# A change to a kernel

A Trainium2 kernel in raw Bass. Each change is traced through the code before it is run; then its result is given, and at the end why.

## The inputs

From the reference program:

~~~python
kernel_name = 'mk_perceiver_d2_seqx_r4_37ab73'
~~~

The reference program's inputs, by name, type and shape:

~~~text
x: float32 [16, 64, 256]
ctx_1024: float32 [16, 1024, 256]
mask_1x1xSxS2_bk0: bool [1, 1, 64, 1024]
L0_xattn_Wq: float32 [256, 256]
L0_xattn_bq: float32 [256]
L0_xattn_Wk: float32 [256, 256]
L0_xattn_bk: float32 [256]
L0_xattn_Wv: float32 [256, 256]
L0_xattn_bv: float32 [256]
L0_xattn_Wo: float32 [256, 256]
L0_xattn_bo: float32 [256]
L0_attn_Wq: float32 [1024, 256]
L0_attn_Wk: float32 [1024, 256]
L0_attn_Wv: float32 [1024, 256]
L0_attn_Wo: float32 [256, 1024]
L0_attn_q_gamma: float32 [64]
L0_attn_q_beta: float32 [64]
L0_attn_k_gamma: float32 [64]
L0_attn_k_beta: float32 [64]
L0_ffn_weights: float32 [256, 256]
L0_ffn_scale: float32 [256]
L0_ffn_bias: float32 [256]
L1_xattn_Wq: float32 [256, 256]
L1_xattn_bq: float32 [256]
L1_xattn_Wk: float32 [256, 256]
L1_xattn_bk: float32 [256]
L1_xattn_Wv: float32 [256, 256]
L1_xattn_bv: float32 [256]
L1_xattn_Wo: float32 [256, 256]
L1_xattn_bo: float32 [256]
L1_attn_ln1_g: float32 [256]
L1_attn_ln1_b: float32 [256]
L1_attn_ln2_g: float32 [256]
L1_attn_ln2_b: float32 [256]
L1_attn_rms_in_w: float32 [256]
L1_attn_Wq: float32 [256, 256]
L1_attn_Wk: float32 [256, 256]
L1_attn_Wv: float32 [256, 512]
L1_attn_conv_q_w: float32 [256, 4]
L1_attn_conv_k_w: float32 [256, 4]
L1_attn_conv_v_w: float32 [512, 4]
L1_attn_Wa: float32 [256, 4]
L1_attn_dt_bias: float32 [4]
L1_attn_A_log: float32 [4]
L1_attn_Wb: float32 [256, 4]
L1_attn_Wg: float32 [256, 512]
L1_attn_o_norm_w: float32 [128]
L1_attn_Wo: float32 [512, 256]
L1_attn_W2: float32 [256, 256]
L1_attn_b2: float32 [256]
L1_ffn_W1: float32 [8, 256, 1024]
L1_ffn_b1: float32 [8, 1024]
L1_ffn_W2: float32 [8, 1024, 256]
L1_ffn_b2: float32 [8, 256]
L1_ffn_Wr: float32 [256, 8]
L1_ffn_br: float32 [8]
~~~

## The kernel

This version passes the check below. Parts that the changes do not touch are left out, as marked.

~~~python
import concourse.bass as bass
from concourse import mybir
from contextlib import ExitStack, contextmanager
import numpy as np
F32 = mybir.dt.float32
BF16 = mybir.dt.bfloat16
U8 = mybir.dt.uint8
U32 = mybir.dt.uint32
ALU = mybir.AluOpType
ACT = mybir.ActivationFunctionType
AXX = mybir.AxisListType.X
P = 128
B, S, D = 16, 64, 256
SK = 1024
N = B * S
NT = N // P
KC = D // P
# ... lines 18 to 68 left out
def ln_sems(sem, tag):
    s = Names()
    s.stats, s.mv, s.veps, s.std, s.rstd, s.xn, s.tp, s.xt = (
        sem(f"{tag}_{n}") for n in ("stats", "meanvar", "vareps", "std", "rstd", "normed", "transposed", "xt"))
    return s
def ln_vector(dve, c, s, src, dst, w):
# ... lines 75 to 84 left out
    for g in range(2):
# ... lines 86 to 89 left out
        for t in range(HT * g, HT * g + HT):
            dve.tensor_scalar(dst[:, t, :], src[:, t, :], w.mv[:, t, 0:1], w.rs[:, t:t + 1],
                              ALU.subtract, ALU.mult).then_inc(s.xn, 1)
# ... lines 93 to 112 left out
def stage_abc(nc, c):
    with stage_semaphores(nc) as ctx:
# ... lines 115 to 121 left out
        xn = sb("xn", [P, NT, D])
# ... lines 123 to 203 left out
        bank = [ctx.enter_context(nc.psum_tensor(f"a_bank{i}", [P, 512], F32)) for i in range(8)]
# ... lines 205 to 210 left out
        A0 = sems("a0_", "stats mv lnv rs xn tp xt")
# ... lines 212 to 219 left out
        NB, NC_, ND = (sems(f"n{s_}_", "stats mv lnv rs xn") for s_ in "bcd")
# ... lines 221 to 225 left out
        def start_of(eng, u):
            return eng.value_load(wst[0:1, bass.ds(u, 1)], min_val=0, max_val=KP - KW)
        @block.sync
        def _(sp):
# ... lines 230 to 240 left out
            def load(b, dst, at, done):
                sp.dma_start(dst, c.d["ctxt"][bass.ds(b, 1), :, bass.ds(at, KW)].rearrange("b (k p) n -> p (b k) n", p=P)
# ... lines 243 to 277 left out
        def _(pool):
# ... lines 279 to 293 left out
            pool.tensor_copy(mw[:, :], madd[:, bass.ds(lo, KW)]).then_inc(z["const"], 1)
# ... lines 295 to 297 left out
            with pool.Fori(0, steps_) as i:
# ... lines 299 to 301 left out
                pool.tensor_copy(qw[:, :, :], qbd[:, :, bass.ds(i % B, 1), :].rearrange("p k b n -> p k (b n)")
                                 ).then_inc(L["qw"], 1)
                pool.tensor_copy(mwl[:, :], madd[:, bass.ds(at, KW)]).then_inc(L["mw"], 1)
# ... lines 305 to 321 left out
            pool.wait_ge(A0["xn"], NT)
# ... lines 323 to 480 left out
        def _(dve):
# ... lines 482 to 487 left out
            def normed(N_, dst, t, rs_count):
                dve.wait_ge(N_["rs"], rs_count)
                dve.tensor_scalar(dst[:, t, :], c.x[:, t, :], w.mv[:, t, 0:1], w.rs[:, t:t + 1],
                                  ALU.subtract, ALU.mult).then_inc(N_["xn"], 1)
# ... lines 492 to 501 left out
            for t in range(4):
                normed(A0, xn, t, 1)
# ... lines 504 to 544 left out
            for t in range(4, 8):
                normed(A0, xn, t, 2)
# ... lines 547 to 562 left out
            with dve.Fori(0, count_of(dve)) as i:
# ... lines 564 to 566 left out
                for j in range(4):
# ... lines 568 to 571 left out
                    dve.tensor_tensor(nms[:, 0, j, :], negmx[:, 0, j, :],
                                      nm[:, bass.ds(b, 1), 2 * j:2 * j + 2].rearrange("p b n -> p (b n)"),
                                      ALU.min).then_inc(L["nm"], 1)
                dve.wait_ge(L["nm"], 4 * i + 4)
                dve.tensor_scalar(nm[:, bass.ds(b, 1), :].rearrange("p b n -> p (b n)"),
                                  nms[:, 0, :, :].rearrange("p j k -> p (j k)"), 1.0, None, ALU.mult).then_inc(L["nmkept"], 1)
                fl = flags[:, bass.ds(u, 1)]
# ... lines 579 to 585 left out
                lb = lacc[:, bass.ds(b, 1), :].rearrange("p b n -> p (b n)")
# ... lines 587 to 591 left out
                ob = oacc[:, bass.ds(b, 1), :, :].rearrange("p b k s -> p (b k) s")
# ... lines 593 to 639 left out
            for b in range(1, B):
# ... lines 641 to 653 left out
                if b > 3 and b % 2 == 0:
                    normed(NB, xn, (b - 4) // 2, (b - 4) // 2 + 1)
# ... lines 656 to 671 left out
            normed(NB, xn, 6, 7)
# ... lines 673 to 683 left out
            for t in range(NT + 2):
# ... lines 685 to 695 left out
                if t > 1:
                    normed(NC_, xn, t - 2, t - 1)
# ... lines 698 to 700 left out
                if t == 0:
                    add(NT - 1, t_bank)
                    normed(NB, xn, 7, 8)
# ... lines 704 to 721 left out
                if t > 2:
                    normed(ND, c.xn, t - 3, t - 2)
            normed(ND, c.xn, NT - 1, NT)
        @block.tensor
        def _(pe):
            for s_ in ("ctfree", "wfree", "nmkept", "folded"):
                pe.sem_inc(L[s_], 1)
# ... lines 729 to 734 left out
            def turn_x(g):
                for k in range(KC):
                    for t in range(4 * g, 4 * g + 4):
                        if k == 0:
                            pe.wait_ge(A0["xn"], t + 1)
                        pe.transpose(bank[2 * g + k][:, (t - 4 * g) * P:(t - 4 * g + 1) * P],
                                     xn[:, t, k * P:(k + 1) * P], c.ident[:, :]).then_inc(A0["tp"], 1)
# ... lines 742 to 812 left out
            with pe.Fori(0, count_of(pe)) as i:
# ... lines 814 to 819 left out
                pe.sem_inc(L["ctfree"], 1)
# ... lines 821 to 834 left out
                pe.sem_inc(L["wfree"], 1)
# ... lines 836 to 865 left out
            def turn_tile(dst, t, done):
                for k in range(KC):
                    m = pe.transpose(dst[:, k * P:(k + 1) * P], xn[:, t, k * P:(k + 1) * P], c.ident[:, :])
# ... lines 869 to 879 left out
            for b in range(1, B):
# ... lines 881 to 911 left out
                else:
                    for t in range(2):
                        pe.wait_ge(NB["xn"], t + 1)
# ... lines 915 to 993 left out
            for t in range(NT + 2):
# ... lines 995 to 1036 left out
                if 0 < t < NT - 1:
                    pe.wait_ge(U["kh"], t + 1)
                    pe.wait_ge(NB["xn"], t + 2)
                    turn_tile(k_banks[1][:, 0:256], t + 1, U["xtp"])
                if t > 1:
                    pe.wait_ge(NC_["xn"], t - 1)
# ... lines 1043 to 1077 left out
    bank = [ctx.enter_context(nc.psum_tensor(f"{tag}_bank{i}", [P, 512], F32)) for i in range(8)] if banks else None
    return sb, sem, sems, bank
def stage_d(nc, c):
    with stage_semaphores(nc) as ctx:
        sb, sem, sems, _ = stage_kit(nc, ctx, "d", banks=False)
        ps = c.ps
        bank = [ps[:, i * 512:(i + 1) * 512] for i in range(8)]
# ... lines 1085 to 1272 left out
        def _(pe):
            def turn_x(t):
                for k in range(KC):
                    m = pe.transpose(m_bank[:, k * P:(k + 1) * P], c.xn[:, t, k * P:(k + 1) * P], c.ident[:, :])
# ... lines 1277 to 1391 left out
def stage_e(nc, c):
    with stage_semaphores(nc) as ctx:
        sb, sem, sems, _ = stage_kit(nc, ctx, "e", banks=False)
        ps = c.ps
        bank = [ps[:, i * 512:(i + 1) * 512] for i in range(8)]
        NB = NT * HG
        w = c.w
        xn, xl, ht = c.xn, c.xl, c.ht
# ... lines 1400 to 1410 left out
        y = xn[:, 0:NT // 2, :].rearrange("p t (a s) -> p (t a) s", s=32)
# ... lines 1412 to 1443 left out
        z = sems("eps proj tap part conv qkv gproj gate gw ab u eb ea re nabs ex den rden zz z2 po lp sp g dec sq ss ssq lrow lrt lsum lss graw rss bk rq2 "
                 "irep lc dabc dbbc kk kq scan dts lT aT lm bdz abd y yout zx x xt0 xt xbd vt bv dl de o osq oss oss2 osd orr ors on "
                 "og ogt ogs enc x1 xs st mv ve sd rs xn xtp xtd f2 b2 gel xout w2b cw w2g fst fmv fve flv frs ftp fxt flg lgs nmr ids")
# ... lines 1447 to 1528 left out
        def _(act):
# ... lines 1530 to 1654 left out
            def gelu(i):
                t = VT[i]
                act.wait_ge(z["b2"], i + 1)
                act.activation(xn[:, t, :], h[:, t, :], ACT.Gelu).then_inc(z["gel"], 1)
# ... lines 1659 to 1687 left out
        def _(dve):
# ... lines 1689 to 1799 left out
            def normed(g):
# ... lines 1801 to 1803 left out
                for t in VT[4 * g:4 * g + 4]:
                    dve.tensor_scalar(xn[:, t, :], x1[:, t, :], w.mv[:, t, 0:1], w.rs[:, t:t + 1], ALU.subtract, ALU.mult
                                      ).then_inc(z["xn"], 1)
# ... lines 1807 to 1810 left out
            def x_out(i):
# ... lines 1812 to 1814 left out
                dve.tensor_tensor(xb[:, t, 0:D], c.x[:, t, :], xn[:, t, :], ALU.add).then_inc(z["xout"], 1)
# ... lines 1816 to 1860 left out
        def _(pe):
# ... lines 1862 to 2015 left out
            def turn_x(i):
                t = VT[i]
                pe.wait_ge(z["xn"], i + 1)
                for k in range(KC):
                    a = pe.transpose(bank[t][:, D + k * P:D + (k + 1) * P], xn[:, t, k * P:(k + 1) * P], c.ident[:, :])
# ... lines 2021 to 2058 left out
def stage_f(nc, c, out):
    with stage_semaphores(nc) as ctx:
        sb, sem, sems, bank = stage_kit(nc, ctx, "f")
# ... lines 2062 to 2064 left out
        xn = c.xn
        w1 = sb("w1", [P, E, KC, F])
        w2 = sb("w2", [P, E, FC, D])
        wr, before, ones, tab, ids = c.f_small
# ... lines 2069 to 2071 left out
        place = tab[:, E + 2 * E * NT:].rearrange("p (s n) -> p s n", s=2)
        lb, sh, ex, cand, hot = (sb(n, [P, NT, E]) for n in "lb sh ex cand hot".split())
        posm, posh = (sb(n, [P, E, NT]) for n in "posm posh".split())
        mx, se, ix = (sb(n, [P, NT]) for n in "mx se ix".split())
        run = sb("run", [P, E * NT])
        cmp_ = sb("cmp", [P, E, NT])
        cnt = sb("cnt", [P, E])
        first = sb("first", [P, E + 1])
        pos = sb("pos", [P, NT])
        posi = sb("posi", [P, NT], U32)
        pick = sb("pick", [P, 2, NT, P])
        ends = sb("ends", [1, E], mybir.dt.int32)
        b2 = sb("b2", [P, E * D])
        xs = sb("xs", [P, 4, WX])
        xsn = sb("xsn", [P, D])
        row = sb("row", [P, 1], U32)
        xts = sb("xts", [P, 2, KC, P])
        hb = sb("hb", [P, FC, P])
        yb = sb("yb", [P, D])
        hy = sb("hy", [P, D])
        z = sems("lb mx sh ex se rse cand ix hot tot rank run cmp cnt zero first posa posb posh pos posi pick xn picked ends scattered "
                 "xs0 xs nrm row rows_out xst xts hid act ypr yb2 yb stored")
        s_w = [sem(f"w{e}") for e in range(E)]
        block = ctx.enter_context(nc.Block())
        of_tile = lambda i: xs[:, bass.ds(i % 4, 1), :].rearrange("p b n -> p (b n)")
        def tiles(eng, body):
            eng.wait_ge(z["ends"], 1)
            at = 0
            for e in range(E):
                end = eng.value_load(ends[0:1, e:e + 1], min_val=e + 1, max_val=MAXT)
                with eng.Fori(at, end) as i:
                    body(e, i)
                at = end
            return at
        @block.sync
        def _(sp):
            for e in range(E):
                if e > 1:
                    sp.wait_ge(s_w[e - 2], 32)
                if e == 2:
                    sp.wait_ge(z["scattered"], 16 * NT)
                    sp.dma_start(xs[:, 2, :], slots[2 * P:3 * P, :]).then_inc(z["xs"], 16)
                    sp.dma_start(xs[:, 0:2, :], slots[0:2 * P, :].rearrange("(b p) d -> p b d", p=P)).then_inc(z["xs0"], 16)
                    sp.wait_ge(z["xs"], 16)
                sp.dma_start(w1[:, e, :, :], c.d["f_w1"][e, :, :].rearrange("(k p) n -> p k n", p=P)).then_inc(s_w[e], 16)
                sp.dma_start(w2[:, e, :, :], c.d["f_w2"][e, :, :].rearrange("(k p) n -> p k n", p=P)).then_inc(s_w[e], 16)
        @block.gpsimd
        def _(pool):
            pool.sem_inc(z["row"], 1)
            pool.dma_start(b2[:, :], c.d["f_b2"].partition_broadcast(P)).then_inc(z["stored"], 16)
            pool.wait_ge(z["rse"], 1)
            pool.wait_ge(z["posi"], 1)
            for t in range(NT):
                pool.indirect_dma_start(slots, bass.IndirectOffsetOnAxis(ap=posi[:, t:t + 1], axis=0),
                                        xb[:, t, :], None).then_inc(z["scattered"], 16)
            pool.wait_ge(z["xs0"], 16)
            def write(e, i):
                pool.wait_ge(z["nrm"], i + 1)
                pool.nop(nofuse=True)
                pool.wait_ge(z["stored"], i * 16 + 16)
                pool.nop(nofuse=True)
                pool.sem_inc(z["rows_out"], 1)
                pool.tensor_copy(row[:, :], of_tile(i)[:, X_ROW:X_ROW + 1].bitcast(U32)).then_inc(z["row"], 1)
                pool.wait_ge(z["row"], i + 2)
                pool.wait_ge(z["yb"], i + 2)
                pool.nop(nofuse=True)
                pool.indirect_dma_start(out, bass.IndirectOffsetOnAxis(ap=row[:, 0:1], axis=0), yb[:, :], None,
                                        bounds_check=N - 1, oob_is_err=False).then_inc(z["stored"], 16)
            end = tiles(pool, write)
            pool.wait_ge(z["stored"], end * 16 + 16)
            pool.nop(nofuse=True)
        @block.scalar
        def _(act):
            def normed(t0, t1):
                for t in range(t0, t1):
                    act.activation(xn[:, t, :], xb[:, t, 0:D], ACT.Identity, scale=xb[:, t, X_RS:X_RS + 1],
                                   bias=xb[:, t, X_NMR:X_NMR + 1]).then_inc(z["xn"], 1)
            normed(0, 2)
            act.wait_ge(z["sh"], 1)
            act.activation(ex[:, :, :], sh[:, :, :], ACT.Exp).then_inc(z["ex"], 1)
# ... lines 2152 to 2162 stand in the diff
                               ).then_inc(z["nrm"], 1)
                act.wait_ge(z["yb"], i + 1)
                act.wait_ge(z["row"], i + 1)
                act.nop(nofuse=True)
                act.dma_start(of_tile(i + 3), slots[bass.ds(i * P + 3 * P, P), :]).then_inc(z["xs"], 16)
            def hidden(e, i):
                for m in range(FC):
                    act.wait_ge(z["hid"], i * FC + (m + 1))
                    act.activation(hb[:, m, :], bank[m % 4][:, 0:P], ACT.Gelu, bias=c.col("f_b1", e * FC + m)
                                   ).then_inc(z["act"], 1)
                next_rows(i)
            end = tiles(act, hidden)
            act.wait_ge(z["xs"], end * 16 + 16)
            act.nop(nofuse=True)
        @block.vector
        def _(dve):
            dve.tensor_tensor(lb[:, :, :], lg[:, :, :], c.row("f_br").unsqueeze(1).to_broadcast([P, NT, E]), ALU.add
                              ).then_inc(z["lb"], 1)
            dve.memset(first[:, 0:1], 0.0).then_inc(z["zero"], 1)
            dve.wait_ge(z["lb"], 1)
            dve.reduce_max(mx[:, :], lb[:, :, :], AXX).then_inc(z["mx"], 1)
            dve.wait_ge(z["mx"], 1)
            dve.tensor_tensor(sh[:, :, :], lb[:, :, :], mx[:, :].unsqueeze(2).to_broadcast([P, NT, E]), ALU.subtract
                              ).then_inc(z["sh"], 1)
            dve.wait_ge(z["sh"], 1)
            dve.scalar_tensor_tensor(cand[:, :, :], sh[:, :, :], 0.0, iota.unsqueeze(1).to_broadcast([P, NT, E]),
                                     ALU.is_ge, ALU.mult).then_inc(z["cand"], 1)
            dve.wait_ge(z["cand"], 1)
            dve.tensor_reduce(ix[:, :], cand[:, :, :], AXX, ALU.min).then_inc(z["ix"], 1)
            dve.wait_ge(z["ix"], 1)
            dve.tensor_tensor(hot[:, :, :], cand[:, :, :], ix[:, :].unsqueeze(2).to_broadcast([P, NT, E]),
                              ALU.is_equal).then_inc(z["hot"], 1)
            dve.wait_ge(z["ex"], 1)
            dve.reduce_sum(se[:, :], ex[:, :, :], AXX).then_inc(z["se"], 1)
            dve.wait_ge(z["se"], 1)
            dve.reciprocal(xb[:, :, X_GATE:X_GATE + 1].rearrange("p t n -> p (t n)"), se[:, :]).then_inc(z["rse"], 1)
            dve.wait_ge(z["tot"], 1)
            dve.tensor_tensor_scan(run[:, :], again, bank[7][:, 0:E * NT], 0.0, ALU.mult, ALU.add).then_inc(z["run"], 1)
            dve.wait_ge(z["run"], 1)
            by_expert = run[:, :].rearrange("p (e t) -> p e t", e=E)
            dve.tensor_tensor(cmp_[:, :, :], by_expert[:, :, NT - 1:NT].to_broadcast([P, E, NT]), over,
                              ALU.is_gt).then_inc(z["cmp"], 1)
            dve.wait_ge(z["rank"], 1)
            dve.tensor_tensor(posm[:, :, :], by_expert, bank[5][:, 0:E * NT].rearrange("p (e t) -> p e t", e=E),
                              ALU.add).then_inc(z["posa"], 1)
            dve.wait_ge(z["cmp"], 1)
            dve.reduce_sum(cnt[:, :], cmp_[:, :, :], AXX).then_inc(z["cnt"], 1)
            dve.wait_ge(z["cnt"], 1)
            dve.wait_ge(z["zero"], 1)
            dve.tensor_tensor_scan(first[:, 1:E + 1], ones[:, 0:E], cnt[:, :], 0.0, ALU.mult, ALU.add).then_inc(z["first"], 1)
            dve.wait_ge(z["first"], 1)
            dve.wait_ge(z["posa"], 1)
            dve.scalar_tensor_tensor(posm[:, :, :], first[:, 0:E].unsqueeze(2).to_broadcast([P, E, NT]), float(P),
                                     posm[:, :, :], ALU.mult, ALU.add).then_inc(z["posb"], 1)
            dve.wait_ge(z["posb"], 1)
            dve.tensor_tensor(posh[:, :, :], posm[:, :, :], hot[:, :, :].rearrange("p t e -> p e t"), ALU.mult).then_inc(z["posh"], 1)
            dve.wait_ge(z["posh"], 1)
            dve.reduce_sum(pos[:, :], posh[:, :, :].rearrange("p e t -> p t e"), AXX).then_inc(z["pos"], 1)
            dve.wait_ge(z["pos"], 1)
            dve.tensor_copy(posi[:, :], pos[:, :]).then_inc(z["posi"], 1)
            for s in range(2):
                for g in range(2):
                    half = slice(4 * g, 4 * g + 4)
# ... lines 2226 to 2244 stand in the diff
                dve.tensor_tensor(hy[:, :], bank[5][:, 0:D], b2[:, e * D:(e + 1) * D], ALU.add).then_inc(z["yb2"], 1)
                dve.wait_ge(z["yb2"], i + 2)
                dve.wait_ge(z["rows_out"], i + 1)
                dve.nop(nofuse=True)
                kept = of_tile(i)
                dve.scalar_tensor_tensor(yb[:, :], hy[:, :], kept[:, X_GATE:X_GATE + 1], kept[:, 0:D], ALU.mult, ALU.add
                                         ).then_inc(z["yb"], 1)
            tiles(dve, out_)
        @block.tensor
        def _(pe):
            warm(pe, c, bank[0][:, 0:P], 16)
            pe.wait_ge(z["hot"], 1)
            by_expert = hot[:, :, :].rearrange("p t e -> p e t")
            pe.matmul(bank[7][:, 0:E * NT].rearrange("p (e t) -> p e t", e=E), ones[:, :], by_expert, start=True, stop=True
                      ).then_inc(z["tot"], 1)
# ... lines 2260 to 2274 stand in the diff
                m.then_inc(z["xst"], 1)
            def tile(e, i):
                pe.wait_ge(z["xts"], i + 1)
                for m in range(FC):
                    pe.wait_ge(z["act"], i * FC + (m + 1))
                    for kk in range(KC):
                        j = pe.matmul(bank[m % 4][:, 0:P], w1[:, e, kk, m * P:(m + 1) * P],
                                      xts[:, bass.ds(i % 2, 1), kk, :].rearrange("p b n -> p (b n)"),
                                      start=(kk == 0), stop=(kk == KC - 1))
                    j.then_inc(z["hid"], 1)
# ... lines 2285 to 2291 stand in the diff
                j.then_inc(z["ypr"], 1)
            def body(e, i):
                pe.wait_ge(s_w[e], 32)
                tile(e, i)
            tiles(pe, body)
def build(nc, d, out):
    ctx = ExitStack()
    with ctx:
        c = Names()
        c.d = d
        c.slots = nc.dram_tensor("slots", ((MAXT + 3) * P, WX), F32, kind="Internal").ap()
        def sb(name, shape, dt=F32):
            return ctx.enter_context(nc.sbuf_tensor(name, shape, dt))
        c.xb = sb("x", [P, NT, WX])
        c.x = c.xb[:, :, 0:D]
        c.xn = sb("xnorm", [P, NT, D])
        c.ident = sb("ident", [P, P])
        c.identb = sb("identb", [P, P], BF16)
        c.eo = sb("evenodd", [P, 2])
        c.cols = sb("cols", [P, NCOLS])
        c.rows = sb("rows", [P, NROWS])
        c.w = Names()
        c.w.st = sb("ln_st", [P, NT, 6])
        c.w.mv = sb("ln_mv", [P, NT, 2])
        c.w.ve = sb("ln_ve", [P, NT])
        c.w.sd = sb("ln_sd", [P, NT])
        c.w.rs = sb("ln_rs", [P, NT])
        c.col = lambda n, i: c.cols[:, COLS[n][0] + i:COLS[n][0] + i + 1]
        c.row = lambda n, i=0, m=None: c.rows[:, ROWS[n][0] + i:ROWS[n][0] + i + (m or ROWS[n][1])]
        c.f_small = [ctx.enter_context(nc.sbuf_tensor(f"f_{n}", shape, dt)) for n, shape, dt in (
            ("wr", [P, KC, E], F32), ("before", [P, P], F32), ("ones", [P, P], F32), ("tab", [P, NTAB_F], F32),
            ("ids", [P, NT], U32))]
        c.lg = sb("logits", [P, NT, E])
        with ExitStack() as held_d:
            def sb_d(name, shape, dt=F32):
                return held_d.enter_context(nc.sbuf_tensor(name, shape, dt))
            c.dk = sb_d("d_k", [P, KC, N])
            c.dv = sb_d("d_v", [P, NT, 2, D])
            c.d_wq, c.d_wo = sb_d("d_wq", [P, KC, D]), sb_d("d_wo", [P, KC, D])
            with ExitStack() as held:
                c.b_weights = [held.enter_context(nc.sbuf_tensor(f"b_{n}", [P, k, m], F32)) for n, k, m in (
                    ("wq", KC, QKV), ("wk", KC, QKV), ("wv", KC, QKV), ("wo", QKV // P, D))]
                stage_abc(nc, c)
            c.ps = held_d.enter_context(nc.psum_tensor("de_ps", [P, 4096], F32))
            c.xl = sb_d("e_xl", [P, NT, D])
            c.ht = sb_d("e_ht", [P, KC, N])
            c.e_wqkv, c.e_wg, c.e_wab = sb_d("e_wqkv", [P, KC, 1024]), sb_d("e_wg", [P, KC, 512]), sb_d("e_wab", [P, KC, 8])
            c.e_wo, c.e_w2 = sb_d("e_wo", [P, HG, D]), sb_d("e_w2", [P, KC, D])
            c.gate = sb_d("e_gate", [P, NT, HG * VD])
            c.e_i2, c.e_i2z, c.e_half = sb_d("e_i2", [P, S]), sb_d("e_i2z", [P, S]), sb_d("e_half", [P, 32])
            c.e_mt = sb_d("e_mt", [P, LEVELS, 32])
            stage_d(nc, c)
            stage_e(nc, c)
        stage_f(nc, c, out)
def kernel(**inputs):
    import numpy as _np
    import concourse.bacc as _bacc
    import ml_dtypes as _ml
    from concourse import mybir as _mybir
    from concourse.bass_utils import run_bass_kernel_spmd as _run
    a = {k: _np.asarray(v) for k, v in inputs.items()}
    col = lambda v: v.reshape(-1, P).T
    mask = _np.ascontiguousarray(a["mask_1x1xSxS2_bk0"][0, 0]).view(_np.uint32)
    cw = _np.concatenate([a["L1_attn_conv_q_w"], a["L1_attn_conv_k_w"], a["L1_attn_conv_v_w"]])
    cols = _np.concatenate(
        [col(a["L0_xattn_bq"]), col(a["L0_xattn_bk"]), col(a["L0_xattn_bv"])]
        + [_np.concatenate([a[n]] * 2).reshape(P, 1) for n in ("L0_attn_q_gamma", "L0_attn_q_beta", "L0_attn_k_gamma",
                                                               "L0_attn_k_beta")]
        + [col(a["L1_xattn_bq"]), col(a["L1_xattn_bk"]), col(a["L1_xattn_bv"]), col(a["L1_attn_ln2_g"]),
           col(a["L1_attn_ln2_b"]), cw.reshape(8, P, 4).transpose(1, 0, 2).reshape(P, 32),
           a["L1_ffn_b1"].reshape(64, P).T], axis=1)
    rows = _np.concatenate([a[n].ravel() for n in (
        "L0_xattn_bo", "L0_ffn_scale", "L0_ffn_bias", "L1_xattn_bo", "L1_attn_ln1_g", "L1_attn_ln1_b",
        "L1_attn_rms_in_w", "L1_attn_b2", "L1_attn_o_norm_w", "L1_attn_dt_bias", "L1_attn_A_log",
        "L1_ffn_br")])
    part = _np.arange(P)
    eye = _np.eye(P, dtype=_np.float32)
    even = (part // HD % 2 == 0)
    i2 = _np.tile(_np.eye(S, dtype=_np.float32), (2, 1))
    s_, t_ = _np.arange(S)[:, None], _np.arange(S)[None, :]
# ... lines 2372 to 2415 left out
~~~

## The check

Each version is built for the chip and then run in the instruction-level simulator with its race detector on. The run must end, and the outputs must be finite and agree with the reference within bounds. A version can fail by a data race, a semaphore race, a deadlock, NaN or inf, wrong values, a read of memory that it has not written, or a refusal by the build. The simulator fills memory that was never written with NaN and refuses most reads of bytes that still belong to an earlier tile.

## Change 1, to the kernel above

~~~diff
--- before.py
+++ after.py
@@ -2152,11 +2152,10 @@
             normed(2, NT)
             act.preload_act_table_set("gelu_and_others")
             act.sem_inc(z["act"], 4)
-            act.sem_inc(z["nrm"], 1)
             act.sem_inc(z["xst"], 1)
             def next_rows(i):
                 act.wait_ge(z["xs"], i * 16 + 16)
-                act.wait_ge(z["xst"], i + 1)
+                act.wait_ge(z["xst"], i + 2)
                 act.nop(nofuse=True)
                 a = of_tile(i + 2)
                 act.activation(xsn[:, :], a[:, 0:D], ACT.Identity, scale=a[:, X_RS:X_RS + 1], bias=a[:, X_NMR:X_NMR + 1]
@@ -2226,19 +2225,19 @@
                     dve.tensor_tensor(pick[:, s, half, :], place[:, s:s + 1, :].to_broadcast([P, 4, P]),
                                       pos[:, half].unsqueeze(2).to_broadcast([P, 4, P]), ALU.is_equal).then_inc(z["pick"], 1)
             dve.tensor_copy(ends[:, :], first[0:1, 1:E + 1]).then_inc(z["ends"], 1)
+            for k in range(KC):
+                dve.wait_ge(z["picked"], 1)
+                m = dve.tensor_copy(xts[:, 0, k, :], bank[4 + 2 * k][:, 0:P])
+            m.then_inc(z["xts"], 1)
+            dve.wait_ge(z["picked"], 2)
+            dve.tensor_copy(xsn[:, :], bank[7][:, 0:D]).then_inc(z["nrm"], 1)
             dve.sem_inc(z["yb"], 1)
-            for s in range(2):
-                dve.wait_ge(z["picked"], s + 1)
-                for k in range(KC):
-                    m = dve.tensor_copy(xts[:, s, k, :], bank[4 + 2 * k + s][:, 0:P])
-                    if s and k == 0:
-                        m.then_inc(z["yb2"], 1)
-                m.then_inc(z["xts"], 1)
+            dve.sem_inc(z["yb2"], 1)
             dve.wait_ge(z["xs0"], 16)
             dve.wait_ge(z["stored"], 16)
             def out_(e, i):
                 dve.wait_ge(z["xst"], i + 2)
-                dve.tensor_scalar(xts[:, bass.ds(i % 2, 1), :, :].rearrange("p b k n -> p (b k n)"), bank[4][:, 0:D],
+                dve.tensor_scalar(xts[:, bass.ds((i + 1) % 2, 1), :, :].rearrange("p b k n -> p (b k n)"), bank[4][:, 0:D],
                                   1.0, None, ALU.mult).then_inc(z["xts"], 1)
                 dve.wait_ge(z["ypr"], i + 1)
                 dve.wait_ge(z["yb"], i + 1)
@@ -2260,15 +2259,19 @@
             pe.matmul(bank[5][:, 0:E * NT].rearrange("p (e t) -> p e t", e=E), before[:, :], by_expert, start=True, stop=True
                       ).then_inc(z["rank"], 1)
             warm(pe, c, bank[0][:, 0:P], 22)
-            for s in range(2):
-                for g in range(2):
-                    pe.wait_ge(z["pick"], 2 * s + g + 1)
-                    pe.wait_ge(z["xn"], 4 * g + 4)
-                    for t in range(4 * g, 4 * g + 4):
-                        for k in range(KC):
-                            m = pe.matmul(bank[4 + 2 * k + s][:, 0:P], xn[:, t, k * P:(k + 1) * P], pick[:, s, t, :],
-                                          start=(t == 0), stop=(t == NT - 1))
-                m.then_inc(z["picked"], 1)
+            for g in range(2):
+                pe.wait_ge(z["pick"], g + 1)
+                pe.wait_ge(z["xn"], 4 * g + 4)
+                for t in range(4 * g, 4 * g + 4):
+                    for k in range(KC):
+                        m = pe.matmul(bank[4 + 2 * k][:, 0:P], xn[:, t, k * P:(k + 1) * P], pick[:, 0, t, :], start=(t == 0),
+                                      stop=(t == NT - 1))
+            m.then_inc(z["picked"], 1)
+            for t in range(NT):
+                if t % 4 == 0:
+                    pe.wait_ge(z["pick"], 3 + t // 4)
+                m = pe.matmul(bank[7][:, 0:D], pick[:, 1, t, :], xn[:, t, :], start=(t == 0), stop=(t == NT - 1))
+            m.then_inc(z["picked"], 1)
             def turn():
                 for k in range(KC):
                     m = pe.transpose(bank[4][:, k * P:(k + 1) * P], xsn[:, k * P:(k + 1) * P], c.ident[:, :])
@@ -2285,7 +2288,7 @@
                 pe.wait_ge(z["yb2"], i + 1)
                 for m in range(FC):
                     if m == 4:
-                        pe.wait_ge(z["nrm"], i + 2)
+                        pe.wait_ge(z["nrm"], i + 1)
                         turn()
                     pe.wait_ge(z["act"], i * FC + (m + 5))
                     j = pe.matmul(bank[5][:, 0:D], hb[:, m, :], w2[:, e, m, :], start=(m == 0), stop=(m == FC - 1))
~~~

### Trace

1. Hunks in order.
 - Scalar queue: `act.sem_inc(z["nrm"], 1)` goes. `next_rows(i)` waits `xst` for `i + 2` instead of `i + 1`.
 - Vector queue, start: `xts` slot 0 is filled from banks 4 and 6. Bank 7 goes to `xsn` with `nrm` +1. `yb2` gets a bare `sem_inc`.
 - `out_`: the `xts` slot becomes `(i + 1) % 2`.
 - Tensor queue, start: the s=0 picks stay in banks 4 and 6. The s=1 pick becomes a row-major product in bank 7 over `0:D`.
 - `tile`: the `nrm` wait becomes `i + 1`.

2. Intended pipeline. Before, tiles 0 and 1 started in `xts`, and trip i turned tile i+2. Now tile 0 starts in `xts[:,0]` and tile 1 starts in `xsn`, and trip i turns tile i+1. `next_rows(i)` still normalises `of_tile(i + 2)`, which turn(i+1) consumes. So tile i+1 goes to slot `(i + 1) % 2`, and `tile` reads `bass.ds(i % 2, 1)`: tile 1 reads slot 1, written by out_(0); tile 2 reads slot 0, written by out_(1). The indices agree.

3. Is the new product the right matrix? `pe.matmul(bank[7][:, 0:D], pick[:, 1, t, :], xn[:, t, :], ...)` contracts over the 128 tokens of t. The stationary operand is tokens × 128 slots and the moving one tokens × 256, so the output is 128 slots × 256 features in fp32, 1 KiB of a 2 KiB bank. The old form gave features × slots, and the transpose by `c.ident` restores that layout. `start` at t=0 and `stop` at t=7 make one group per bank. Values match.

4. Inputs of that product. The `pick` increments run s=0/g=0, s=0/g=1, s=1/g=0, s=1/g=1, giving 1 to 4. `pe.wait_ge(z["pick"], 3 + t // 4)` gives 3 at t=0 and 4 at t=4. The removed s=1 waits on `xn` are covered, because the s=0 pass already waited for 8 at g=1.

5. Bank 7 was first written under `tot` and read by the scan into `run`. The vector queue waits on `run` before everything leading to `pick`, so pick ≥ 3 puts the overwrite after that read. Bank 5 was read by the `posa` instruction. Its old guard was the `yb2` increment on a copy out of bank 5, and now it is `dve.sem_inc(z["yb2"], 1)`, which the sequencer runs by itself. Could it fire before the bank 5 read ended? `dve.wait_ge(z["posa"], 1)` stands earlier on that queue, so the read has completed by then, and bank 5 receives no pick any more.

6. Start of the vector queue. `picked` reaches 1 on the last bank 6 matmul. The Trainium skill's tensor engine page says that matmuls start and complete in program order, so bank 4 is ready too. The k=0 copy carries no increment; the one on k=1 must cover it. The PSUM page calls the vector queue strict FIFO, and the two copies touch separate banks and separate `xts` ranges. The old s=0 copies likewise put their only increment on k=1. While they run, the tensor queue writes only bank 7. The bank 7 copy waits for `picked` 2.

7. `xts` counts. It starts at 1, then gains one per `out_`. Tile 0 needs 1. Tile 1 needs 2, supplied by out_(0). Tile i needs i+1, supplied by out_(i-1). WAR: out_(i) overwrites slot `(i + 1) % 2`, last read by tile i-1. It first waits `xst` ≥ i+2, which is turn(i), and that turn is behind all of tile i-1 on the tensor queue. Bank 4: turn(i) follows the `xts` ≥ i+1 wait, hence the bank 4 read of out_(i-1), and turn(0) follows the first copies.

8. `nrm` counts. Vector gives 1, then `next_rows(i)` takes it to i+2. Can the scalar increment meet `nrm` ≥ 1 in place of the vector one? `next_rows(0)` waits `xst` ≥ 2, which needs turn(0), which itself waits `nrm` ≥ 1. So the vector increment is first. In general turn(i+1) needs i+2, from `next_rows(i)`, so the increments form one chain.

9. `xst` counts: the scalar `sem_inc` gives 1 and each turn one more. Turn(0) no longer depends on `next_rows(0)`. Is the initial increment still ordered before it? At m=0 to 3 tile 0 waits `act` 5 to 8. Those values need the gelus, which stand after `act.sem_inc(z["xst"], 1)` on the scalar queue. So it is. Turn(i+1) cannot run until `next_rows(i)` has passed its own `xst` ≥ i+2, so each value has one source.

10. `xsn` hazards. Vector writes it, turn(0) reads it after `nrm` ≥ 1, and `next_rows(0)` overwrites it after `xst` ≥ 2. On a middle trip, i=3, `next_rows(3)` waits 5 = initial plus turns 0 to 3. Turn(4) waits `nrm` 5 = vector plus `next_rows` 0 to 3. With the wait left at `i + 1` tile i's row would be lost, but the diff raises it to `i + 2`.

11. Liveness. Trip i of the tensor queue needs `next_rows(i-1)`, whose `nrm` increment precedes its `yb` and `row` waits. `next_rows(i)` needs turn(i), reached once gelus 0 to 3 of trip i are done; the scalar queue finishes all gelus first. Those gelus need only the first matmul phase. On the last trip T-1, `next_rows` waits `xst` T+1 = 1 + T turns, and all of them occur. No cycle.

12. Do earlier turns loosen the DMA ordering of `xs`? `kept = of_tile(i)` in out_(i) is now ordered by turn(i) and `nrm` i+1, hence `next_rows(i-1)`, which waited for `xs` of tile i+1 and so for tile i. For i=0 and 1, `xs0` covers. The pool's `nrm` ≥ i+1 means the same `next_rows(i-1)` as before. The DMA into slot `(i + 3) % 4` still waits `yb` ≥ i+1 and `row` ≥ i+1, so tile i-1's vector and pool reads are over; the scalar read of that tile, in `next_rows(i-3)`, precedes `nrm` i-1 and so lies behind the same chain.

13. Legality. `xsn` is [P, D] fp32, copied by the vector engine from PSUM. `(i + 1) % 2` has the form of `(i + 3) % 4` from `of_tile(i + 3)`. No space is added.

14. Weighing. No fault was found. The riskiest new access is the scalar write of `xsn` in `next_rows(0)` against turn(0)'s read, and `act.wait_ge(z["xst"], i + 2)` closes it, with the gelu waits ordering the initial increment. The forecast is that the version passes.

Verdict before the run: it passes the check (chance of passing: 91 in 100).

### Result

The version passed the check. It also gave the right result on a Trainium2 chip.

## Why change 1 passed

A near version failed with a semaphore race:

~~~text
SemaphoreRace: Pool (I-8074) waits for semaphore $128 f_nrm >= 1, which can be met by Activation (I-8444) (incremented it to 1) and also by Activation (I-8444) (incremented it to 1), DVE (I-9334) (incremented it to 2), Activation (I-8525) (incremented it to 3): on hardware the wait may pass after either.
~~~

From that version to this one:

~~~diff
--- before.py
+++ after.py
@@ -2153,5 +2153,4 @@
             act.preload_act_table_set("gelu_and_others")
             act.sem_inc(z["act"], 4)
-            act.sem_inc(z["nrm"], 1)
             act.sem_inc(z["xst"], 1)
             def next_rows(i):
@@ -2290,5 +2289,5 @@
                 for m in range(FC):
                     if m == 4:
-                        pe.wait_ge(z["nrm"], i + 2)
+                        pe.wait_ge(z["nrm"], i + 1)
                         turn()
                     pe.wait_ge(z["act"], i * FC + (m + 5))
~~~

The easiest place to break was `nrm`, which now has two writers: the vector copy into `xsn` and the scalar activation in `next_rows`. In the near version `act.sem_inc(z["nrm"], 1)` still stood. Nothing orders it against the vector copy's `.then_inc(z["nrm"], 1)`, so either can take the count to 1. The message reports this race at the Pool wait `f_nrm >= 1`: it names Activation (I-8444), which incremented the count to 1, and also a set that adds DVE (I-9334), which incremented it to 2. The waiting line is likely the first trip of `pool.wait_ge(z["nrm"], i + 1)`.

Deleting the scalar increment leaves the vector copy as the only source of 1, and the tensor queue's threshold drops to `i + 1` to match. The next increment cannot overtake it: `next_rows(0)` waits `xst` for 2, the second `xst` increment comes from turn(0), and turn(0) waits `nrm` for 1. On trip 4, turn(4) needs 5, which is the copy plus `next_rows` 0 to 3, so each value has one source.

The deciding rule, that an increment which a wait does not count, and which could meet it in place of one it counts, must be ordered after that wait or after the increments it counts, is the one the message reports broken. The ordering chain comes from the code.

The trace in hindsight. The forecast was right, and step 8 decided it: it asked whether a scalar increment could meet `nrm` 1 in place of the vector one and closed that with the `xst` chain. The near version shows a race of that kind with the priming increment, whose removal step 1 lists; the `xst` chain covers only the increments of `next_rows`. Step 9 rightly covers the initial `xst` increment through `act` 5 to 8. Step 10 is false in "tile i's row would be lost": before `next_rows(i)`, `xsn` holds tile i+1's rows (tile 1 at i=0), as step 2 implies. Its counts of 5 and 5 recount correctly. The result settles, for the checker, the early copy-increment and bare `yb2` doubts of steps 5 and 6; the chip run gave right values.

To carry over. When the first increment of a semaphore moves to another engine, check that the old engine's priming increment is gone, that every threshold is recounted, and that the old engine's next increment is ordered behind the new one, or behind the waits that count the new one and not it.
